# A change to a kernel

A Trainium2 kernel in raw Bass for eight cores. Each change is traced through the code before it is run; then its result is given, and at the end why.

## The inputs

From the reference program:

~~~python
kernel_name = 'mk_seq_postln_d1_jaxref_1024_6555d8'
def setup_inputs(seed: int = 0):
    np.random.seed(seed)
    _w = jnp.asarray
    def _L0_attn_setup():
        import jax, jax.numpy as jnp
        import numpy as np
        B, S, D, H = (2, 2048, 1024, 16)
        HD = D // H
        key = jax.random.key(seed)
        k1, k2, k3 = jax.random.split(key, 3)
        x = jax.random.normal(k1, (B, S, D), dtype=jnp.float32)
        c_attn_kernel = 0.02 * jax.random.normal(k2, (3 * D, D), dtype=jnp.float32)
        c_attn_bias = jnp.zeros((3 * D,), dtype=jnp.float32)
        c_proj_kernel = 0.02 * jax.random.normal(k3, (D, D), dtype=jnp.float32)
        c_proj_bias = jnp.zeros((D,), dtype=jnp.float32)
        return {'hidden_states': x, 'c_attn_kernel': c_attn_kernel, 'c_attn_bias': c_attn_bias, 'c_proj_kernel': c_proj_kernel, 'c_proj_bias': c_proj_bias}
    _L0_attn_in = _L0_attn_setup()
    def _L0_ffn_setup():
        import jax, jax.numpy as jnp
        import numpy as np
        N_EMBD = 1024
        N_STATE = 4096
        key = jax.random.key(seed)
        k_x, k_w1, k_b1, k_w2, k_b2 = jax.random.split(key, 5)
        x = jax.random.normal(k_x, (4, 2048, N_EMBD), dtype=jnp.float32)
        w1 = jax.random.normal(k_w1, (N_EMBD, N_STATE), dtype=jnp.float32) * (1.0 / np.sqrt(N_EMBD))
        b1 = jax.random.normal(k_b1, (N_STATE,), dtype=jnp.float32) * 0.02
        w2 = jax.random.normal(k_w2, (N_STATE, N_EMBD), dtype=jnp.float32) * (1.0 / np.sqrt(N_STATE))
        b2 = jax.random.normal(k_b2, (N_EMBD,), dtype=jnp.float32) * 0.02
        return {'x': x, 'w1': w1, 'b1': b1, 'w2': w2, 'b2': b2}
    _L0_ffn_in = _L0_ffn_setup()
    _d = {
        "L0_attn_hidden_states": _L0_attn_in["hidden_states"],
        "L0_attn_c_attn_kernel": _L0_attn_in["c_attn_kernel"],
        "L0_attn_c_attn_bias": _L0_attn_in["c_attn_bias"],
        "L0_attn_c_proj_kernel": _L0_attn_in["c_proj_kernel"],
        "L0_attn_c_proj_bias": _L0_attn_in["c_proj_bias"],
        "L0_ffn_w1": _L0_ffn_in["w1"],
        "L0_ffn_b1": _L0_ffn_in["b1"],
        "L0_ffn_w2": _L0_ffn_in["w2"],
        "L0_ffn_b2": _L0_ffn_in["b2"],
    }
    _x0 = _d["L0_attn_hidden_states"]
    _d["L0_attn_hidden_states"] = jax.random.normal(jax.random.fold_in(jax.random.key(seed), 1), (8, 4096, 1024), dtype=_x0.dtype)
    del _x0
    return _d
~~~

## The kernel

This version passes the check below.

~~~python
import numpy as np
import ml_dtypes
from collections import deque
import concourse.bass as bass
import concourse.mybir as mybir
from concourse.bass_utils import run_bass_kernel_spmd
F32 = mybir.dt.float32
BF16 = mybir.dt.bfloat16
AF = mybir.ActivationFunctionType
ALU = mybir.AluOpType
AX = mybir.AxisListType
S = 4096
D = 1024
FF = 4096
NPAIR = 8
NG = 8
QB = 512
NKT = 32
TB = 256
NB = S // TB
EPS = 1e-5
class Lane:
    def __init__(self, nc, eng, name):
        self.eng = eng
        self.sem = nc.alloc_semaphore("s_" + name)
        self.count = 0
        self.items = []
        self.fuse = name in ("act", "dve")
    def put(self, emit, *after, mark=True):
        if mark:
            self.count += 1
        self.items.append((emit, after, (self.sem, 1) if mark else None))
        return (self.sem, self.count) if mark else None
    def dma(self, slot, out, in_, *after):
        slot.value += 16
        self.items.append(
            (lambda e=self.eng: e.dma_start(out=out, in_=in_), after, (slot.sem, 16))
        )
        return (slot.sem, slot.value)
    def run(self):
        seen = {}
        for emit, after, inc in self.items:
            waits = {}
            for tok in after:
                if tok is None:
                    continue
                sem, val = tok
                if seen.get(sem, 0) >= val:
                    continue
                waits[sem] = max(waits.get(sem, 0), val)
            for sem, val in waits.items():
                seen[sem] = val
            todo = list(waits.items())
            held = todo.pop() if (todo and self.fuse) else None
            for sem, val in todo:
                self.eng.wait_ge(sem, val)
            done = emit()
            first, last = done if isinstance(done, tuple) else (done, done)
            if held is not None:
                first.wait_op(held[0], held[1], "sem-ge")
            if inc is not None:
                last.then_inc(inc[0], inc[1])
class Slot:
    def __init__(self, nc, name):
        self.sem = nc.alloc_semaphore("d_" + name)
        self.value = 0
def build_nc():
    nc = bass.Bass("TRN2", target_bir_lowering=False)
    def din(name, shape):
        return nc.dram_tensor(name, shape, F32, kind="ExternalInput").ap()
    x_d = din("x", [S, D])
    xb_d = din("xb", [NG, 128, 8 * QB])
    wqk_d = din("wqk", [NPAIR, 128, 2048])
    wv_d = din("wv", [4, 128, 2048])
    wp_d = din("wp", [D, D])
    w1_d = din("w1", [D, FF])
    w2_d = din("w2", [FF, D])
    bqk_d = din("bqk", [128, 16])
    bv_d = din("bv", [1, D])
    bp_d = din("bp", [1, D])
    b1_d = din("b1", [128, 32])
    b2_d = din("b2", [1, D])
    out_d = nc.dram_tensor("out", [S, D], F32, kind="ExternalOutput").ap()
    attn_d = nc.dram_tensor("attn_s", [128, NPAIR, S], BF16, kind="Internal").ap()
    den_d = nc.dram_tensor("den_s", [3, 1024], F32, kind="Internal").ap()
    rec_d = nc.dram_tensor("rec_s", [3, 1024], F32, kind="Internal").ap()
    idb_d = nc.inline_tensor(np.eye(128, dtype=np.float32).astype(ml_dtypes.bfloat16), "idb")
    tri = (np.arange(128)[None, :] >= np.arange(128)[:, None]).astype(np.float32)
    tri_d = nc.inline_tensor(tri.astype(ml_dtypes.bfloat16), "tri")
    def sb(name, cols, dt, parts=128):
        return nc.alloc_sbuf_tensor(name, [parts, cols], dt).ap()
    idb = sb("idb_s", 128, BF16)
    tri_s = sb("tri_s", 128, BF16)
    ones = sb("ones", 128, BF16)
    bqk = sb("bqk_s", 16, F32)
    b1 = sb("b1_s", 32, F32)
    stat = sb("stat", 512, F32)
    cb = sb("cb", 64, F32)
    wide = sb("wide", 64, F32)
    lnst = sb("lnst", 256, F32)
    cexp = sb("cexp", 4, F32)
    bvb = sb("bvb", D, F32)
    wpT = sb("wpT", 8 * 1024, BF16)
    bigA = sb("xT", 8 * S, BF16)
    bigB = sb("qkv", 4 * S + 2 * 32 * 260, BF16)
    bigC = sb("work", 27 * 1024, BF16)
    xT = bigA
    w1 = bigA
    q2 = [bigB[:, S * i : S * i + S] for i in range(2)]
    k2 = [bigB[:, 2 * S + S * i : 2 * S + S * i + S] for i in range(2)]
    va = [bigB[:, 4 * S + 8320 * i : 4 * S + 8320 * i + 8320] for i in range(2)]
    w2 = bigB[:, 0 : 32 * 1024]
    c_at = [0]
    def cut(cols, dt=BF16):
        n = cols * (2 if dt == F32 else 1)
        a = bigC[:, c_at[0] : c_at[0] + n]
        c_at[0] += n
        assert c_at[0] <= 27 * 1024, c_at[0]
        return a.bitcast(F32) if dt == F32 else a
    wqk = [cut(2048) for _ in range(2)]
    wv = [cut(2048) for _ in range(2)]
    pbuf = [cut(1024) for _ in range(5)]
    attU = [cut(1024, F32) for _ in range(3)]
    rb = [cut(1024, F32) for _ in range(2)]
    attC = [cut(512) for _ in range(2)]
    sq = [cut(512) for _ in range(2)]
    c_at[0] = 0
    xbuf = [cut(2048, F32) for _ in range(3)]
    atb = [cut(2048) for _ in range(2)]
    x2T = [cut(2048) for _ in range(2)]
    x2b = cut(2048)
    hbuf = [cut(TB) for _ in range(4)]
    bpb = cut(D, F32)
    b2b = cut(D, F32)
    PS = nc.alloc_psum_tensor("ps", [128, 4096], F32).ap()
    def bank(i):
        return PS[:, 512 * i : 512 * i + 512]
    pe = Lane(nc, nc.tensor, "pe")
    act = Lane(nc, nc.scalar, "act")
    dve = Lane(nc, nc.vector, "dve")
    pool = Lane(nc, nc.gpsimd, "pool")
    sp = Lane(nc, nc.sync, "sp")
    t, v, sc, gp = nc.tensor, nc.vector, nc.scalar, nc.gpsimd
    slots = {}
    def slot(name):
        if name not in slots:
            slots[name] = Slot(nc, name)
        return slots[name]
    ld_x = [None] * NG
    ld_qk = {}
    ld_v = {}
    ld_qk[0] = pool.dma(slot("wqk0"), wqk[0], wqk_d[0])
    ld_x[0] = pool.dma(slot("x0"), xT.rearrange("p (f g c) -> p f g c", f=8, g=NG)[:, :, 0, :],
                       xb_d[0].rearrange("p (f c) -> p f c", f=8))
    ld_v[0] = pool.dma(slot("wv0"), wv[0], wv_d[0])
    for g in range(1, NG):
        ld_x[g] = pool.dma(slot(f"x{g}"), xT.rearrange("p (f g c) -> p f g c", f=8, g=NG)[:, :, g, :],
                           xb_d[g].rearrange("p (f c) -> p f c", f=8))
        if g == 1:
            ld_qk[1] = pool.dma(slot("wqk1"), wqk[1], wqk_d[1])
    ld_v[1] = pool.dma(slot("wv1"), wv[1], wv_d[1])
    ld_wp = pool.dma(slot("wp"), wpT.rearrange("p (k c) -> p k c", k=8),
                     wp_d.rearrange("(k p) c -> p k c", p=128))
    ld_bqk = sp.dma(slot("bqk"), bqk, bqk_d)
    ld_tri = sp.dma(slot("tri"), tri_s, tri_d.ap())
    ld_bv = sp.dma(slot("bv"), bvb, bv_d.broadcast_to([128, D]))
    ld_idb = sp.dma(slot("idb"), idb, idb_d.ap())
    ld_b1 = sp.dma(slot("b1"), b1, b1_d)
    t_ones = dve.put(lambda: v.memset(ones, 1.0))
    t_va = [dve.put(lambda i=i: v.memset(
        va[i].rearrange("p (a c) -> p a c", c=65)[:, :, 64:65], 1.0)) for i in range(2)]
    t_cexp = dve.put(lambda: v.memset(cexp, -0.5))
    gb_free = [None, None]
    gb_next = [0]
    def gbank():
        i = gb_next[0]
        gb_next[0] = 1 - i
        return i
    t_qk = {}
    t_cb = {}
    t_v = {}
    wqk_done = {}
    wv_done = {}
    q2_done = {}
    va_done = {}
    sq_free = [None, None]
    sq_next = [0]
    t_rd = {}
    t_kmn = {}
    def qk_steps(p, qi, g):
        st = {}
        w = wqk[p % 2]
        def step(fc):
            def go():
                if fc == 0:
                    st["b"] = gbank()
                b = st["b"]
                last = fc == 7
                tok = pe.put(
                    lambda: t.matmul(
                        bank(4 + b),
                        w[:, 1024 * qi + 128 * fc : 1024 * qi + 128 * fc + 128],
                        xT[:, S * fc + QB * g : S * fc + QB * g + QB],
                        start=fc == 0, stop=last),
                    *((gb_free[b], ld_qk[p], ld_x[g]) if fc == 0 else ()), mark=last)
                if last:
                    dst = (q2 if qi == 0 else k2)[p % 2][:, QB * g : QB * g + QB]
                    ev = dve.put(
                        lambda: v.tensor_scalar(
                            dst, bank(4 + b), bqk[:, 8 * qi + p : 8 * qi + p + 1], None, ALU.add),
                        tok, ld_bqk, q2_done.get(p - 2))
                    gb_free[b] = ev
                    t_qk[p, qi, g] = ev
                    wqk_done[p] = tok
            return go
        return [(1.0, step(fc)) for fc in range(8)]
    def norm_steps(p, qi, g):
        def square():
            i = sq_next[0]
            sq_next[0] = 1 - i
            src = (q2 if qi == 0 else k2)[p % 2][:, QB * g : QB * g + QB]
            tsq = dve.put(lambda: v.tensor_mul(sq[i], src, src), t_qk[p, qi, g], sq_free[i])
            st["i"], st["t"] = i, tsq
        def summed():
            i, b = st["i"], gbank()
            tok = pe.put(lambda: t.matmul(bank(4 + b), ones, sq[i], start=True, stop=True),
                         st["t"], t_ones, gb_free[b])
            sq_free[i] = tok
            c = 16 * p + 8 * qi + g
            ev = dve.put(lambda: v.reduce_max(stat[:, c : c + 1], bank(4 + b), axis=AX.X), tok)
            gb_free[b] = ev
            t_rd[p, qi, g] = ev
        st = {}
        return square, summed
    def bound(p, g):
        kc = 16 * p + 8 + g
        qc = 16 * p + g
        m = 128 + 8 * p + g
        if g == 0:
            t_kmn[p, g] = dve.put(
                lambda: v.tensor_scalar_mul(stat[:, m : m + 1], stat[:, kc : kc + 1], -0.0625),
                t_rd[p, 1, g])
        else:
            t_kmn[p, g] = dve.put(
                lambda: v.scalar_tensor_tensor(
                    stat[:, m : m + 1], stat[:, kc : kc + 1], -0.0625, stat[:, m - 1 : m],
                    ALU.mult, ALU.min),
                t_rd[p, 1, g], t_kmn[p, g - 1])
        t_cb[p, g] = dve.put(
            lambda: v.scalar_tensor_tensor(
                cb[:, 8 * p + g : 8 * p + g + 1], stat[:, qc : qc + 1], -0.0625,
                stat[:, m : m + 1], ALU.mult, ALU.add),
            t_kmn[p, g], t_rd[p, 0, g])
    def qk_block(p, g):
        sq0, sm0 = norm_steps(p, 0, g)
        sq1, sm1 = norm_steps(p, 1, g)
        def fin():
            sm1()
            bound(p, g)
        out = qk_steps(p, 0, g)
        out.append((0.0, sq0))
        kst = qk_steps(p, 1, g)
        out += kst[:6]
        out.append((1.0, sm0))
        out += kst[6:]
        out.append((0.0, sq1))
        return out, [(1.0, fin)]
    def v_steps(vp, a):
        st = {}
        w = wv[vp % 2]
        def step(h):
            def go():
                if h == 0:
                    st["b"] = gbank()
                b = st["b"]
                tok = None
                for fc in (2 * h, 2 * h + 1):
                    last = fc == 7
                    tok = pe.put(
                        lambda fc=fc, last=last: t.matmul(
                            bank(4 + b)[:, 0:256],
                            xT[:, S * fc + 128 * a : S * fc + 128 * a + 128],
                            w[:, 256 * fc : 256 * fc + 256],
                            start=fc == 0, stop=last),
                        *((gb_free[b], ld_v[vp], ld_x[a // 4]) if fc == 0 else ()), mark=last)
                if h == 3:
                    ev = dve.put(
                        lambda: v.tensor_tensor(
                            va[vp % 2].rearrange("p (a h c) -> p a h c", a=NKT, h=4)[:, a, :, 0:64],
                            bank(4 + b)[:, 0:256].rearrange("p (h c) -> p h c", h=4),
                            bvb[:, 256 * vp : 256 * vp + 256].rearrange("p (h c) -> p h c", h=4),
                            ALU.add),
                        tok, ld_bv, t_va[vp % 2], va_done.get(vp - 2))
                    gb_free[b] = ev
                    t_v[vp, a] = ev
                    wv_done[vp] = tok
            return go
        return [(1.0, step(h)) for h in range(4)]
    def joined(blocks):
        out, tail = [], []
        for work, nxt in blocks:
            out += work[:4] + tail + work[4:]
            tail = nxt
        return out + tail
    def qkv0(g):
        work, tail = qk_block(0, g)
        for a in range(4 * g, 4 * g + 4):
            vs = v_steps(0, a)
            if a == 4 * g:
                vs = vs[:2] + tail + vs[2:]
            work += vs
        return work
    def next_steps(p):
        out = []
        if p + 1 < NPAIR:
            out += joined([qk_block(p + 1, g) for g in range(NG)])
        tiles = {1: (1, 0, 32), 2: (2, 0, 16), 3: (2, 16, 32), 4: (3, 0, 16), 5: (3, 16, 32)}
        if p in tiles:
            vp, lo, hi = tiles[p]
            vs = [s for a in range(lo, hi) for s in v_steps(vp, a)]
            out = vs + out
        return out
    units = [(p, g, j) for p in range(NPAIR) for g in range(NG) for j in range(4 * g + 4)]
    NU = len(units)
    t_st = {}
    t_ex = {}
    t_pv = {}
    uev_tok = [None, None]
    attU_free = [None] * 3
    rb_free = [None] * 2
    attC_free = [None] * 2
    wide_free = [None] * 3
    t_attn = {}
    def first_col(g, j):
        return max(0, 128 * (j - 4 * g))
    def put_scores(i):
        p, g, j = units[i]
        c0 = first_col(g, j)
        u = i % 2
        def go():
            a = b = None
            for h in range(2):
                b = t.matmul(
                    PS[:, 1024 * u + 512 * h + c0 : 1024 * u + 512 * h + 512],
                    k2[p % 2][64 * h : 64 * h + 64, 128 * j : 128 * j + 128],
                    q2[p % 2][64 * h : 64 * h + 64, QB * g + c0 : QB * g + QB],
                    start=True, stop=True)
                a = a or b
            return a, b
        t_st[i] = pe.put(go, t_ex.get(i - 2), t_qk[p, 0, g], t_qk[p, 1, g])
    def put_exp(i):
        p, g, j = units[i]
        c0 = first_col(g, j)
        u = i % 2
        pb = pbuf[i % 5].rearrange("p (h c) -> p h c", h=2)[:, :, c0:]
        ps = PS[:, 1024 * u : 1024 * u + 1024].rearrange("p (h c) -> p h c", h=2)[:, :, c0:]
        tok = act.put(
            lambda: sc.activation(pb, ps, AF.Exp, bias=cb[:, 8 * p + g : 8 * p + g + 1], scale=0.125),
            t_cb[p, g], t_pv.get(i - 5), t_st[i])
        t_ex[i] = tok
        if j < 4 * g:
            return tok
        def mask():
            a = b = None
            for h in range(2):
                q = pbuf[i % 5][:, 512 * h + c0 : 512 * h + c0 + 128]
                b = v.tensor_tensor(q, q, tri_s, ALU.mult)
                a = a or b
            return a, b
        return dve.put(mask, tok, ld_tri)
    t_p = {}
    def put_values(i):
        p, g, j = units[i]
        c0 = first_col(g, j)
        last = j == 4 * g + 3
        for h in range(2):
            hd = 2 * (p % 2) + h
            tok = pe.put(
                lambda h=h, hd=hd: t.matmul(
                    PS[0:65, 3072 + 512 * h + c0 : 3584 + 512 * h],
                    va[(p // 2) % 2][:, 260 * j + 65 * hd : 260 * j + 65 * hd + 65],
                    pbuf[i % 5][:, 512 * h + c0 : 512 * h + 512],
                    start=j == 0, stop=last),
                t_p[i], t_v[p // 2, j], uev_tok[h] if j == 0 else None, mark=h == 1 or last)
            if last:
                n = (NG * p + g) % 3
                uev_tok[h] = dve.put(
                    lambda h=h, n=n: v.tensor_copy(
                        attU[n][0:65, 512 * h : 512 * h + 512],
                        PS[0:65, 3072 + 512 * h : 3584 + 512 * h]),
                    tok, attU_free[n])
        t_pv[i] = tok
        if last:
            q2_done[p] = tok
            va_done[p // 2] = tok
    def tail_a(p, g):
        n = (NG * p + g) % 3
        st = sp.dma(slot(f"da{n}"), den_d[n : n + 1, :], attU[n][64:65, 0:1024], *uev_tok, wide_free[n])
        return sp.dma(slot(f"db{n}"), wide[:, 16 * n : 16 * n + 8],
                      den_d[n : n + 1, :].rearrange("o (q c) -> (o q) c", q=128), st)
    def tail_b(p, g, ldw):
        k = NG * p + g
        n = k % 3
        rc = dve.put(lambda: v.reciprocal(wide[:, 16 * n + 8 : 16 * n + 16], wide[:, 16 * n : 16 * n + 8]),
                     ldw, wide_free[n])
        st = sp.dma(slot(f"dc{n}"), rec_d[n : n + 1, :].rearrange("o (q c) -> (o q) c", q=128),
                    wide[:, 16 * n + 8 : 16 * n + 16], rc)
        wide_free[n] = st
        bc = sp.dma(slot(f"dd{k % 2}"), rb[k % 2][0:64, :], rec_d[n : n + 1, :].broadcast_to([64, 1024]),
                    st, rb_free[k % 2])
        for h in range(2):
            nm = pool.put(
                lambda h=h: gp.tensor_tensor(
                    attC[k % 2][64 * h : 64 * h + 64, :], attU[n][0:64, 512 * h : 512 * h + 512],
                    rb[k % 2][0:64, 512 * h : 512 * h + 512], ALU.mult),
                bc, attC_free[k % 2])
        attU_free[n] = nm
        rb_free[k % 2] = nm
        attC_free[k % 2] = sp.dma(slot(f"at{k % 2}"), attn_d[:, p, QB * g : QB * g + QB], attC[k % 2], nm)
        t_attn[p, g] = attC_free[k % 2]
    for c, go in qkv0(0):
        go()
    fill = deque()
    credit = [0.0]
    rate = [0.0]
    def run_fill(all_=False):
        while fill and (all_ or credit[0] >= fill[0][0]):
            c, go = fill.popleft()
            credit[0] -= c
            go()
        if all_:
            credit[0] = 0.0
    waiting = deque()
    tails = deque()
    loads_done = {}
    put_scores(0)
    for i, (p, g, j) in enumerate(units):
        if j == 0:
            if p == 0:
                run_fill(all_=True)
                if g + 1 < NG:
                    fill.extend(qkv0(g + 1))
                    rate[0] = 34.0 / (4 * g + 3)
                else:
                    fill.extend(next_steps(0))
                    rate[0] = sum(c for c, _ in fill) / 28.0
            elif g == 0:
                run_fill(all_=True)
                if p + 1 < NPAIR and p + 1 not in ld_qk:
                    ld_qk[p + 1] = pool.dma(slot(f"wqk{(p + 1) % 2}"), wqk[(p + 1) % 2], wqk_d[p + 1],
                                            wqk_done[p - 1])
                if p in (2, 4):
                    vp = p // 2 + 1
                    ld_v[vp] = pool.dma(slot(f"wv{vp % 2}"), wv[vp % 2], wv_d[vp], wv_done[vp - 2])
                fill.extend(next_steps(p))
                rate[0] = sum(c for c, _ in fill) / 138.0
        if p == 0 and g == NG - 1 and j == 28:
            run_fill(all_=True)
        if i + 1 < NU:
            if units[i + 1][0] != p:
                run_fill(all_=True)
            elif p == 0 and units[i + 1][1] != g:
                run_fill(all_=True)
            put_scores(i + 1)
        t_p[i] = put_exp(i)
        credit[0] += rate[0]
        run_fill()
        waiting.append(i)
        hold = 3 if units[waiting[0]][2] == 0 and i + 1 < NU else 2
        while waiting and i - waiting[0] >= hold:
            k = waiting.popleft()
            put_values(k)
            kp, kg, kj = units[k]
            if kj == 4 * kg + 3:
                tails.append((i, kp, kg, tail_a(kp, kg)))
            hold = 2
        while tails and i - tails[0][0] >= 9:
            _, kp, kg, ldw = tails.popleft()
            tail_b(kp, kg, ldw)
    while waiting:
        k = waiting.popleft()
        put_values(k)
        kp, kg, kj = units[k]
        if kj == 4 * kg + 3:
            tails.append((0, kp, kg, tail_a(kp, kg)))
    end_pe = t_pv[NU - 1]
    end_uev = uev_tok[1]
    while tails:
        _, kp, kg, ldw = tails.popleft()
        tail_b(kp, kg, ldw)
    end_pool = rb_free[(NPAIR * NG - 1) % 2]
    xT_free = wqk_done[NPAIR - 1]
    ld_w1 = [pool.dma(slot(f"w1_{f}"), w1[:, FF * f : FF * f + FF], w1_d[128 * f : 128 * f + 128, :],
                      xT_free, wv_done[3]) for f in range(8)]
    free_b = [q2_done[6], q2_done[7]]
    ld_w2 = []
    for c in range(16):
        lo = 2048 * c
        need = end_pe if (lo // S) % 2 == 1 or lo >= 4 * S else q2_done[6]
        ld_w2.append(pool.dma(
            slot(f"w2_{c}"), w2[:, lo : lo + 2048].rearrange("p (k c) -> p k c", k=2),
            w2_d[256 * c : 256 * c + 256, :].rearrange("(k p) c -> p k c", p=128), need))
    ld_bp = sp.dma(slot("bp"), bpb, bp_d.broadcast_to([128, D]), end_pool, end_pe, attC_free[0], attC_free[1])
    ld_b2 = sp.dma(slot("b2"), b2b, b2_d.broadcast_to([128, D]))
    t_x = {}
    t_at = {}
    st_out = {}
    t_atfree = {}
    t_xT = {}
    x2T_free = {}
    def load_block(b):
        if b >= NB:
            return
        n = b % 3
        t_x[b] = sp.dma(slot(f"xr{n}"), xbuf[n].rearrange("p (c f) -> p c f", c=2),
                        x_d[TB * b : TB * b + TB, :].rearrange("(c p) f -> p c f", p=128),
                        st_out.get(b - 3), *((end_pool, end_pe) if b < 3 else ()))
        t_at[b] = sp.dma(slot(f"ar{b % 2}"), atb[b % 2].rearrange("p (k c) -> p k c", k=8),
                         attn_d[:, :, TB * b : TB * b + TB],
                         t_attn[NPAIR - 1, b // 2], t_attn[NPAIR - 2, b // 2], t_atfree.get(b - 2))
    load_block(0)
    load_block(1)
    pj_free = [uev_tok[0], uev_tok[1]]
    pj_next = [0]
    t_y = {}
    t_pre = {}
    t_x2 = {}
    t_x2b = {}
    x2b_free = [None, None]
    def add_bias(b):
        n = b % 3
        for c in range(2):
            t_pre[b, c] = pool.put(
                lambda c=c: gp.tensor_tensor(
                    xbuf[n][:, 1024 * c : 1024 * c + 1024], xbuf[n][:, 1024 * c : 1024 * c + 1024],
                    bpb, ALU.add),
                t_x[b], ld_bp)
    def norm_of(b, c, which, after):
        n = b % 3
        o = 64 * which + 32 * c
        y = xbuf[n][:, 1024 * c : 1024 * c + 1024]
        bs = [dve.put(lambda h=h: v.bn_stats(lnst[:, o + 6 * h : o + 6 * h + 6],
                                             y[:, 512 * h : 512 * h + 512]), after[h]) for h in range(2)]
        ag = dve.put(lambda: v.bn_aggr(lnst[:, o + 12 : o + 14], lnst[:, o : o + 12]), *bs)
        ve = dve.put(lambda: v.tensor_scalar_add(lnst[:, o + 14 : o + 15], lnst[:, o + 13 : o + 14], EPS), ag)
        rs = pool.put(lambda: gp.tensor_tensor(lnst[:, o + 16 : o + 17], lnst[:, o + 14 : o + 15],
                                               cexp[:, 0:1], ALU.pow), ve, t_cexp)
        nm = dve.put(lambda: v.scalar_tensor_tensor(
            lnst[:, o + 17 : o + 18], lnst[:, o + 12 : o + 13], -1.0, lnst[:, o + 16 : o + 17],
            ALU.mult, ALU.mult), rs)
        return lnst[:, o + 16 : o + 17], lnst[:, o + 17 : o + 18], nm
    def proj_steps(b):
        n = b % 3
        out = []
        for c in range(2):
            for oh in range(2):
                st = {}
                def step(k, c=c, oh=oh, st=st):
                    def go():
                        if k == 0:
                            st["b"] = pj_next[0]
                            pj_next[0] = 1 - pj_next[0]
                        u = st["b"]
                        tok = pe.put(
                            lambda: t.matmul(
                                bank(6 + u), atb[b % 2][:, 256 * k + 128 * c : 256 * k + 128 * c + 128],
                                wpT[:, 1024 * k + 512 * oh : 1024 * k + 512 * oh + 512],
                                start=k == 0, stop=k == 7),
                            *((pj_free[u], t_at[b], ld_wp) if k == 0 else ()), mark=k == 7)
                        if k == 7:
                            y = xbuf[n][:, 1024 * c + 512 * oh : 1024 * c + 512 * oh + 512]
                            pj_free[u] = t_y[b, c, oh] = dve.put(
                                lambda: v.tensor_tensor(y, bank(6 + u), y, ALU.add), tok, t_pre[b, c])
                            t_atfree[b] = tok
                            if oh == 1:
                                norm1(b, c)
                    return go
                out += [(1.0, step(k)) for k in range(8)]
        return out
    def norm1(b, c):
        n = b % 3
        scl, sft, nm = norm_of(b, c, 0, [t_y[b, c, 0], t_y[b, c, 1]])
        y = xbuf[n][:, 1024 * c : 1024 * c + 1024]
        t_x2b[b, c] = dve.put(
            lambda: v.tensor_scalar(x2b[:, 1024 * c : 1024 * c + 1024], y, scl, sft, ALU.mult, ALU.add),
            nm, x2b_free[c])
        aff = dve.put(lambda: v.tensor_scalar(y, y, scl, sft, ALU.mult, ALU.add), nm, t_x2b[b, c])
        t_x2[b, c] = pool.put(lambda: gp.tensor_tensor(y, y, b2b, ALU.add), aff, ld_b2)
    def turn_steps(b):
        out = []
        for c in range(2):
            def go(c=c):
                u = pj_next[0]
                pj_next[0] = 1 - u
                pb = bank(6 + u).bitcast(BF16)
                def turns():
                    r = a = None
                    for f in range(8):
                        r = t.transpose(pb[:, 128 * f : 128 * f + 128],
                                        x2b[:, 1024 * c + 128 * f : 1024 * c + 128 * f + 128], idb)
                        a = a or r
                    return a, r
                tok = pe.put(turns, t_x2b[b, c], pj_free[u], ld_idb)
                x2b_free[c] = tok
                pj_free[u] = t_xT[b, c] = dve.put(
                    lambda: v.tensor_copy(
                        x2T[b % 2].rearrange("p (f c) -> p f c", f=8)[:, :, 128 * c : 128 * c + 128],
                        pb.rearrange("p (f c) -> p f c", f=8)),
                    tok, x2T_free.get(b - 2))
            out.append((2.0, go))
        return out
    f1_free = [gb_free[0], gb_free[1]]
    t_f1 = {}
    t_h = {}
    h_free = [None] * 4
    f2_free = [None] * 4
    f2_free[0] = f2_free[1] = t_ex[NU - 2]
    f2_free[2] = f2_free[3] = t_ex[NU - 1]
    def put_f1(ui):
        b, hc = divmod(ui, 32)
        def go():
            r = a = None
            for f in range(8):
                r = t.matmul(bank(4 + ui % 2)[:, 0:TB],
                             w1[:, FF * f + 128 * hc : FF * f + 128 * hc + 128],
                             x2T[b % 2][:, TB * f : TB * f + TB], start=f == 0, stop=f == 7)
                a = a or r
            return a, r
        t_f1[ui] = pe.put(go, f1_free[ui % 2], t_xT[b, 0], t_xT[b, 1], *(ld_w1 if ui == 0 else ()))
        x2T_free[b] = t_f1[ui]
        f1_free[ui % 2] = t_h[ui] = act.put(
            lambda: sc.activation(hbuf[ui % 4], bank(4 + ui % 2)[:, 0:TB], AF.Gelu, bias=b1[:, hc : hc + 1]),
            t_f1[ui], h_free[ui % 4], ld_b1)
    def put_f2(ui):
        b, hc = divmod(ui, 32)
        def go():
            r = a = None
            for c in range(2):
                for oh in range(2):
                    r = t.matmul(bank(2 * c + oh), hbuf[ui % 4][:, 128 * c : 128 * c + 128],
                                 w2[:, 1024 * hc + 512 * oh : 1024 * hc + 512 * oh + 512],
                                 start=hc == 0, stop=hc == 31)
                    a = a or r
            return a, r
        tok = pe.put(go, t_h[ui], ld_w2[hc // 2], *(f2_free if hc == 0 else ()))
        h_free[ui % 4] = tok
        return tok
    def finish(b, tok):
        n = b % 3
        sts = []
        for c in range(2):
            ys = []
            for oh in range(2):
                y = xbuf[n][:, 1024 * c + 512 * oh : 1024 * c + 512 * oh + 512]
                f2_free[2 * c + oh] = dve.put(
                    lambda c=c, oh=oh, y=y: v.tensor_tensor(y, bank(2 * c + oh), y, ALU.add),
                    tok, t_x2[b, c])
                ys.append(f2_free[2 * c + oh])
            sts.append(ys)
        fin = []
        for c in range(2):
            scl, sft, nm = norm_of(b, c, 1, sts[c])
            y = xbuf[n][:, 1024 * c : 1024 * c + 1024]
            fin.append(dve.put(
                lambda y=y, scl=scl, sft=sft: v.tensor_scalar(y, y, scl, sft, ALU.mult, ALU.add), nm))
        st_out[b] = sp.dma(slot(f"st{n}"), out_d[TB * b : TB * b + TB, :].rearrange("(c p) f -> p c f", p=128),
                           xbuf[n].rearrange("p (c f) -> p c f", c=2), *fin)
    add_bias(0)
    for c, go in proj_steps(0):
        go()
    load_block(2)
    add_bias(1)
    for c, go in turn_steps(0):
        go()
    pending_end = []
    extra = deque()
    credit = 0.0
    put_f1(0)
    put_f1(1)
    for ui in range(32 * NB):
        b, hc = divmod(ui, 32)
        if hc == 0 and b + 1 < NB:
            extra.extend(proj_steps(b + 1))
        if hc == 20 and b + 1 < NB:
            extra.extend(turn_steps(b + 1))
        if hc == 2 and b + 2 < NB:
            add_bias(b + 2)
        credit += 2.0
        while extra and credit >= extra[0][0]:
            c, go = extra.popleft()
            credit -= c
            go()
        if not extra:
            credit = 0.0
        tok = put_f2(ui)
        if ui + 2 < 32 * NB:
            put_f1(ui + 2)
        if hc == 31:
            finish(b, tok)
            load_block(b + 3)
    for name, s_ in slots.items():
        if name.startswith("st"):
            sp.items.append((lambda: None, ((s_.sem, s_.value),), None))
    with nc.Block() as blk:
        @blk.tensor
        def _(eng):
            pe.run()
        @blk.scalar
        def _(eng):
            act.run()
        @blk.vector
        def _(eng):
            dve.run()
        @blk.gpsimd
        def _(eng):
            pool.run()
        @blk.sync
        def _(eng):
            sp.run()
    return nc
def make_in_maps(inputs, n_cores=8):
    x = np.ascontiguousarray(inputs["L0_attn_hidden_states"])
    wqkv = np.asarray(inputs["L0_attn_c_attn_kernel"])
    bqkv = np.asarray(inputs["L0_attn_c_attn_bias"])
    c = np.ascontiguousarray
    shared = {
        "wqk": c(wqkv[: 2 * D].reshape(2, 8, 128, 8, 128).transpose(1, 4, 0, 3, 2)).reshape(8, 128, 2048),
        "wv": c(wqkv[2 * D :].reshape(4, 256, 8, 128).transpose(0, 3, 2, 1)).reshape(4, 128, 2048),
        "wp": c(np.asarray(inputs["L0_attn_c_proj_kernel"]).T),
        "w1": c(inputs["L0_ffn_w1"]),
        "w2": c(inputs["L0_ffn_w2"]),
        "bqk": c(bqkv[: 2 * D].reshape(16, 128).T),
        "bv": c(bqkv[2 * D :]).reshape(1, D),
        "bp": c(inputs["L0_attn_c_proj_bias"]).reshape(1, D),
        "b1": c(np.asarray(inputs["L0_ffn_b1"]).reshape(32, 128).T),
        "b2": c(inputs["L0_ffn_b2"]).reshape(1, D),
    }
    maps = []
    for i in range(n_cores):
        xb = c(x[i].reshape(NG, QB, 8, 128).transpose(0, 3, 2, 1)).reshape(NG, 128, 8 * QB)
        maps.append(dict(shared, x=c(x[i]), xb=xb))
    return maps
def kernel(**inputs):
    n_cores = 8
    nc = build_nc()
    in_maps = make_in_maps(inputs, n_cores)
    res = run_bass_kernel_spmd(nc, in_maps, core_ids=list(range(n_cores)))
    return np.stack([r["out"] for r in res.results], axis=0)
~~~

## The check

Each version is built for the chip and then run in the instruction-level simulator with its race detector on. The run must end, and the outputs must be finite and agree with the reference within bounds. A version can fail by a data race, a semaphore race, a deadlock, NaN or inf, wrong values, a read of memory that it has not written, or a refusal by the build. The simulator fills memory that was never written with NaN and refuses most reads of bytes that still belong to an earlier tile.

## Change 1, to the kernel above

~~~diff
--- before.py
+++ after.py
@@ -106,9 +106,10 @@
     bigC = sb("work", 27 * 1024, BF16)
     xT = bigA
     w1 = bigA
-    q2 = [bigB[:, S * i : S * i + S] for i in range(2)]
-    k2 = [bigB[:, 2 * S + S * i : 2 * S + S * i + S] for i in range(2)]
-    va = [bigB[:, 4 * S + 8320 * i : 4 * S + 8320 * i + 8320] for i in range(2)]
+    HB = 2 * S + 32 * 260
+    q2 = [bigB[:, HB * i : HB * i + S] for i in range(2)]
+    k2 = [bigB[:, HB * i + S : HB * i + 2 * S] for i in range(2)]
+    va = [bigB[:, HB * i + 2 * S : HB * i + HB] for i in range(2)]
     w2 = bigB[:, 0 : 32 * 1024]
     c_at = [0]
     def cut(cols, dt=BF16):
@@ -125,13 +126,18 @@
     attC = [cut(512) for _ in range(2)]
     sq = [cut(512) for _ in range(2)]
     c_at[0] = 0
-    xbuf = [cut(2048, F32) for _ in range(3)]
-    atb = [cut(2048) for _ in range(2)]
-    x2T = [cut(2048) for _ in range(2)]
+    xbuf = [cut(2048, F32)]
     x2b = cut(2048)
+    x2T = [cut(2048)]
+    xbuf.append(cut(2048, F32))
+    atb = [None, cut(2048)]
+    x2T.append(cut(2048))
+    xbuf.append(cut(2048, F32))
+    b2b = cut(D, F32)
+    c_at[0] = 24 * 1024
     hbuf = [cut(TB) for _ in range(4)]
-    bpb = cut(D, F32)
-    b2b = cut(D, F32)
+    atb[0] = cut(2048)
+    bpb = bvb
     PS = nc.alloc_psum_tensor("ps", [128, 4096], F32).ap()
     def bank(i):
         return PS[:, 512 * i : 512 * i + 512]
@@ -149,12 +155,19 @@
     ld_x = [None] * NG
     ld_qk = {}
     ld_v = {}
-    ld_qk[0] = pool.dma(slot("wqk0"), wqk[0], wqk_d[0])
-    ld_x[0] = pool.dma(slot("x0"), xT.rearrange("p (f g c) -> p f g c", f=8, g=NG)[:, :, 0, :],
-                       xb_d[0].rearrange("p (f c) -> p f c", f=8))
+    xTv = xT.rearrange("p (f g c) -> p f g c", f=8, g=NG)
+    pool.dma(slot("wqk0"), wqk[0][:, 0:1024], wqk_d[0][:, 0:1024])
+    first_x = []
+    for f in range(0, 8, 2):
+        first_x += [pool.dma(slot(f"x0_{f}"), xTv[:, f : f + 2, 0, :],
+                             xb_d[0][:, QB * f : QB * f + 2 * QB].rearrange("p (f c) -> p f c", f=2)), None]
+        if f == 2:
+            ld_qk[0] = pool.dma(slot("wqk0b"), wqk[0][:, 1024:2048], wqk_d[0][:, 1024:2048])
+    ld_q0 = (slots["wqk0"].sem, 16)
+    ld_x[0] = first_x[6]
     ld_v[0] = pool.dma(slot("wv0"), wv[0], wv_d[0])
     for g in range(1, NG):
-        ld_x[g] = pool.dma(slot(f"x{g}"), xT.rearrange("p (f g c) -> p f g c", f=8, g=NG)[:, :, g, :],
+        ld_x[g] = pool.dma(slot(f"x{g}"), xTv[:, :, g, :],
                            xb_d[g].rearrange("p (f c) -> p f c", f=8))
         if g == 1:
             ld_qk[1] = pool.dma(slot("wqk1"), wqk[1], wqk_d[1])
@@ -202,7 +215,9 @@
                         w[:, 1024 * qi + 128 * fc : 1024 * qi + 128 * fc + 128],
                         xT[:, S * fc + QB * g : S * fc + QB * g + QB],
                         start=fc == 0, stop=last),
-                    *((gb_free[b], ld_qk[p], ld_x[g]) if fc == 0 else ()), mark=last)
+                    *((gb_free[b], ld_q0 if (p, qi) == (0, 0) else ld_qk[p], ld_x[g] if g else None)
+                      if fc == 0 else ()),
+                    *((first_x[fc],) if g == 0 else ()), mark=last)
                 if last:
                     dst = (q2 if qi == 0 else k2)[p % 2][:, QB * g : QB * g + QB]
                     ev = dve.put(
@@ -413,11 +428,148 @@
                 lambda h=h: gp.tensor_tensor(
                     attC[k % 2][64 * h : 64 * h + 64, :], attU[n][0:64, 512 * h : 512 * h + 512],
                     rb[k % 2][0:64, 512 * h : 512 * h + 512], ALU.mult),
-                bc, attC_free[k % 2])
+                bc, attC_free[k % 2], t_pre.get((0, 1)))
         attU_free[n] = nm
         rb_free[k % 2] = nm
         attC_free[k % 2] = sp.dma(slot(f"at{k % 2}"), attn_d[:, p, QB * g : QB * g + QB], attC[k % 2], nm)
         t_attn[p, g] = attC_free[k % 2]
+    ld_w1 = []
+    ld_w2 = []
+    def load_w1():
+        for f in range(8):
+            ld_w1.append(pool.dma(
+                slot(f"w1_{f}"), w1[:, FF * f : FF * f + FF], w1_d[128 * f : 128 * f + 128, :],
+                wqk_done[NPAIR - 1], wv_done[3]))
+    def load_w2(lo, hi, *after):
+        for c in range(lo, hi):
+            ld_w2.append(pool.dma(
+                slot(f"w2_{c}"), w2[:, 2048 * c : 2048 * c + 2048].rearrange("p (k c) -> p k c", k=2),
+                w2_d[256 * c : 256 * c + 256, :].rearrange("(k p) c -> p k c", p=128), *after))
+    ld_vec = {}
+    block_mem = [None, (), ()]
+    t_x = {}
+    t_at = {}
+    st_out = {}
+    t_atfree = {}
+    t_xT = {}
+    x2T_free = {}
+    def load_block(b):
+        if b >= NB:
+            return
+        n = b % 3
+        if b == 0:
+            ld_vec["bp"] = sp.dma(slot("bp"), bpb, bp_d.broadcast_to([128, D]), t_v[3, NKT - 1])
+            block_mem[0] = (wqk_done[NPAIR - 1], wqk_done[NPAIR - 2], wv_done[2], wv_done[3])
+        t_x[b] = sp.dma(slot(f"xr{n}"), xbuf[n].rearrange("p (c f) -> p c f", c=2),
+                        x_d[TB * b : TB * b + TB, :].rearrange("(c p) f -> p c f", p=128),
+                        st_out.get(b - 3), *(block_mem[n] if b < 3 else ()))
+        t_at[b] = sp.dma(slot(f"ar{b % 2}"), atb[b % 2].rearrange("p (k c) -> p k c", k=8),
+                         attn_d[:, :, TB * b : TB * b + TB],
+                         t_attn[NPAIR - 1, b // 2], t_attn[NPAIR - 2, b // 2], t_atfree.get(b - 2),
+                         *(block_mem[1] if b == 1 else ()))
+    pj_free = [None, None]
+    pj_next = [0]
+    t_y = {}
+    t_pre = {}
+    t_x2 = {}
+    t_aff = {}
+    t_x2b = {}
+    x2b_free = [None, None]
+    def add_bias(b):
+        n = b % 3
+        for c in range(2):
+            t_pre[b, c] = pool.put(
+                lambda c=c: gp.tensor_tensor(
+                    xbuf[n][:, 1024 * c : 1024 * c + 1024], xbuf[n][:, 1024 * c : 1024 * c + 1024],
+                    bpb, ALU.add),
+                t_x[b], ld_vec["bp"])
+    def norm_of(b, c, which, after):
+        n = b % 3
+        o = 64 * which + 32 * c
+        y = xbuf[n][:, 1024 * c : 1024 * c + 1024]
+        bs = [dve.put(lambda h=h: v.bn_stats(lnst[:, o + 6 * h : o + 6 * h + 6],
+                                             y[:, 512 * h : 512 * h + 512]), after[h]) for h in range(2)]
+        ag = dve.put(lambda: v.bn_aggr(lnst[:, o + 12 : o + 14], lnst[:, o : o + 12]), *bs)
+        ve = dve.put(lambda: v.tensor_scalar_add(lnst[:, o + 14 : o + 15], lnst[:, o + 13 : o + 14], EPS), ag)
+        rs = pool.put(lambda: gp.tensor_tensor(lnst[:, o + 16 : o + 17], lnst[:, o + 14 : o + 15],
+                                               cexp[:, 0:1], ALU.pow), ve, t_cexp)
+        nm = dve.put(lambda: v.scalar_tensor_tensor(
+            lnst[:, o + 17 : o + 18], lnst[:, o + 12 : o + 13], -1.0, lnst[:, o + 16 : o + 17],
+            ALU.mult, ALU.mult), rs)
+        return lnst[:, o + 16 : o + 17], lnst[:, o + 17 : o + 18], nm
+    def proj_steps(b, early=False):
+        n = b % 3
+        out = []
+        for c in range(2):
+            for oh in range(2):
+                st = {}
+                def step(k, c=c, oh=oh, st=st):
+                    def go():
+                        if k == 0:
+                            if early:
+                                st["b"] = gbank()
+                            else:
+                                st["b"] = pj_next[0]
+                                pj_next[0] = 1 - pj_next[0]
+                        u = st["b"]
+                        out_bank, held = (bank(4 + u), gb_free) if early else (bank(6 + u), pj_free)
+                        tok = pe.put(
+                            lambda: t.matmul(
+                                out_bank, atb[b % 2][:, 256 * k + 128 * c : 256 * k + 128 * c + 128],
+                                wpT[:, 1024 * k + 512 * oh : 1024 * k + 512 * oh + 512],
+                                start=k == 0, stop=k == 7),
+                            *((held[u], t_at[b], ld_wp) if k == 0 else ()), mark=k == 7)
+                        if k == 7:
+                            y = xbuf[n][:, 1024 * c + 512 * oh : 1024 * c + 512 * oh + 512]
+                            held[u] = t_y[b, c, oh] = dve.put(
+                                lambda: v.tensor_tensor(y, out_bank, y, ALU.add), tok, t_pre[b, c])
+                            t_atfree[b] = tok
+                            if oh == 1:
+                                norm1(b, c)
+                    return go
+                out += [(1.0, step(k)) for k in range(8)]
+        return out
+    def norm1(b, c):
+        n = b % 3
+        scl, sft, nm = norm_of(b, c, 0, [t_y[b, c, 0], t_y[b, c, 1]])
+        y = xbuf[n][:, 1024 * c : 1024 * c + 1024]
+        t_x2b[b, c] = dve.put(
+            lambda: v.tensor_scalar(x2b[:, 1024 * c : 1024 * c + 1024], y, scl, sft, ALU.mult, ALU.add),
+            nm, x2b_free[c])
+        aff = dve.put(lambda: v.tensor_scalar(y, y, scl, sft, ALU.mult, ALU.add), nm, t_x2b[b, c])
+        t_aff[b, c] = aff
+        if b > 0:
+            add_b2(b, c)
+    def add_b2(b, c):
+        y = xbuf[b % 3][:, 1024 * c : 1024 * c + 1024]
+        t_x2[b, c] = pool.put(lambda: gp.tensor_tensor(y, y, b2b, ALU.add), t_aff[b, c], ld_vec["b2"])
+    def turn_steps(b, early=False):
+        out = []
+        for c in range(2):
+            def go(c=c):
+                if early:
+                    u = gbank()
+                    pb, held = bank(4 + u).bitcast(BF16), gb_free
+                else:
+                    u = pj_next[0]
+                    pj_next[0] = 1 - u
+                    pb, held = bank(6 + u).bitcast(BF16), pj_free
+                def turns():
+                    r = a = None
+                    for f in range(8):
+                        r = t.transpose(pb[:, 128 * f : 128 * f + 128],
+                                        x2b[:, 1024 * c + 128 * f : 1024 * c + 128 * f + 128], idb)
+                        a = a or r
+                    return a, r
+                tok = pe.put(turns, t_x2b[b, c], held[u], ld_idb)
+                x2b_free[c] = tok
+                held[u] = t_xT[b, c] = dve.put(
+                    lambda: v.tensor_copy(
+                        x2T[b % 2].rearrange("p (f c) -> p f c", f=8)[:, :, 128 * c : 128 * c + 128],
+                        pb.rearrange("p (f c) -> p f c", f=8)),
+                    tok, x2T_free.get(b - 2))
+            out.append((2.0, go))
+        return out
     for c, go in qkv0(0):
         go()
     fill = deque()
@@ -428,11 +580,10 @@
             c, go = fill.popleft()
             credit[0] -= c
             go()
-        if all_:
+        if all_ or not fill:
             credit[0] = 0.0
     waiting = deque()
     tails = deque()
-    loads_done = {}
     put_scores(0)
     for i, (p, g, j) in enumerate(units):
         if j == 0:
@@ -454,6 +605,15 @@
                     ld_v[vp] = pool.dma(slot(f"wv{vp % 2}"), wv[vp % 2], wv_d[vp], wv_done[vp - 2])
                 fill.extend(next_steps(p))
                 rate[0] = sum(c for c, _ in fill) / 138.0
+            if p == NPAIR - 1 and g == 0:
+                load_w1()
+            if p == NPAIR - 1 and g == 1:
+                load_w2(0, 8, q2_done[NPAIR - 2])
+            if p == NPAIR - 1 and g == 4:
+                load_block(0)
+                add_bias(0)
+                fill.extend(proj_steps(0, True) + turn_steps(0, True))
+                rate[0] = 0.45
         if p == 0 and g == NG - 1 and j == 28:
             run_fill(all_=True)
         if i + 1 < NU:
@@ -484,131 +644,19 @@
         if kj == 4 * kg + 3:
             tails.append((0, kp, kg, tail_a(kp, kg)))
     end_pe = t_pv[NU - 1]
-    end_uev = uev_tok[1]
     while tails:
         _, kp, kg, ldw = tails.popleft()
         tail_b(kp, kg, ldw)
     end_pool = rb_free[(NPAIR * NG - 1) % 2]
-    xT_free = wqk_done[NPAIR - 1]
-    ld_w1 = [pool.dma(slot(f"w1_{f}"), w1[:, FF * f : FF * f + FF], w1_d[128 * f : 128 * f + 128, :],
-                      xT_free, wv_done[3]) for f in range(8)]
-    free_b = [q2_done[6], q2_done[7]]
-    ld_w2 = []
-    for c in range(16):
-        lo = 2048 * c
-        need = end_pe if (lo // S) % 2 == 1 or lo >= 4 * S else q2_done[6]
-        ld_w2.append(pool.dma(
-            slot(f"w2_{c}"), w2[:, lo : lo + 2048].rearrange("p (k c) -> p k c", k=2),
-            w2_d[256 * c : 256 * c + 256, :].rearrange("(k p) c -> p k c", p=128), need))
-    ld_bp = sp.dma(slot("bp"), bpb, bp_d.broadcast_to([128, D]), end_pool, end_pe, attC_free[0], attC_free[1])
-    ld_b2 = sp.dma(slot("b2"), b2b, b2_d.broadcast_to([128, D]))
-    t_x = {}
-    t_at = {}
-    st_out = {}
-    t_atfree = {}
-    t_xT = {}
-    x2T_free = {}
-    def load_block(b):
-        if b >= NB:
-            return
-        n = b % 3
-        t_x[b] = sp.dma(slot(f"xr{n}"), xbuf[n].rearrange("p (c f) -> p c f", c=2),
-                        x_d[TB * b : TB * b + TB, :].rearrange("(c p) f -> p c f", p=128),
-                        st_out.get(b - 3), *((end_pool, end_pe) if b < 3 else ()))
-        t_at[b] = sp.dma(slot(f"ar{b % 2}"), atb[b % 2].rearrange("p (k c) -> p k c", k=8),
-                         attn_d[:, :, TB * b : TB * b + TB],
-                         t_attn[NPAIR - 1, b // 2], t_attn[NPAIR - 2, b // 2], t_atfree.get(b - 2))
-    load_block(0)
+    load_w2(8, 16, end_pe)
+    block_mem[1] = block_mem[2] = (end_pool, end_pe)
+    ld_vec["b2"] = sp.dma(slot("b2"), b2b, b2_d.broadcast_to([128, D]), end_pool, end_pe)
     load_block(1)
-    pj_free = [uev_tok[0], uev_tok[1]]
-    pj_next = [0]
-    t_y = {}
-    t_pre = {}
-    t_x2 = {}
-    t_x2b = {}
-    x2b_free = [None, None]
-    def add_bias(b):
-        n = b % 3
-        for c in range(2):
-            t_pre[b, c] = pool.put(
-                lambda c=c: gp.tensor_tensor(
-                    xbuf[n][:, 1024 * c : 1024 * c + 1024], xbuf[n][:, 1024 * c : 1024 * c + 1024],
-                    bpb, ALU.add),
-                t_x[b], ld_bp)
-    def norm_of(b, c, which, after):
-        n = b % 3
-        o = 64 * which + 32 * c
-        y = xbuf[n][:, 1024 * c : 1024 * c + 1024]
-        bs = [dve.put(lambda h=h: v.bn_stats(lnst[:, o + 6 * h : o + 6 * h + 6],
-                                             y[:, 512 * h : 512 * h + 512]), after[h]) for h in range(2)]
-        ag = dve.put(lambda: v.bn_aggr(lnst[:, o + 12 : o + 14], lnst[:, o : o + 12]), *bs)
-        ve = dve.put(lambda: v.tensor_scalar_add(lnst[:, o + 14 : o + 15], lnst[:, o + 13 : o + 14], EPS), ag)
-        rs = pool.put(lambda: gp.tensor_tensor(lnst[:, o + 16 : o + 17], lnst[:, o + 14 : o + 15],
-                                               cexp[:, 0:1], ALU.pow), ve, t_cexp)
-        nm = dve.put(lambda: v.scalar_tensor_tensor(
-            lnst[:, o + 17 : o + 18], lnst[:, o + 12 : o + 13], -1.0, lnst[:, o + 16 : o + 17],
-            ALU.mult, ALU.mult), rs)
-        return lnst[:, o + 16 : o + 17], lnst[:, o + 17 : o + 18], nm
-    def proj_steps(b):
-        n = b % 3
-        out = []
-        for c in range(2):
-            for oh in range(2):
-                st = {}
-                def step(k, c=c, oh=oh, st=st):
-                    def go():
-                        if k == 0:
-                            st["b"] = pj_next[0]
-                            pj_next[0] = 1 - pj_next[0]
-                        u = st["b"]
-                        tok = pe.put(
-                            lambda: t.matmul(
-                                bank(6 + u), atb[b % 2][:, 256 * k + 128 * c : 256 * k + 128 * c + 128],
-                                wpT[:, 1024 * k + 512 * oh : 1024 * k + 512 * oh + 512],
-                                start=k == 0, stop=k == 7),
-                            *((pj_free[u], t_at[b], ld_wp) if k == 0 else ()), mark=k == 7)
-                        if k == 7:
-                            y = xbuf[n][:, 1024 * c + 512 * oh : 1024 * c + 512 * oh + 512]
-                            pj_free[u] = t_y[b, c, oh] = dve.put(
-                                lambda: v.tensor_tensor(y, bank(6 + u), y, ALU.add), tok, t_pre[b, c])
-                            t_atfree[b] = tok
-                            if oh == 1:
-                                norm1(b, c)
-                    return go
-                out += [(1.0, step(k)) for k in range(8)]
-        return out
-    def norm1(b, c):
-        n = b % 3
-        scl, sft, nm = norm_of(b, c, 0, [t_y[b, c, 0], t_y[b, c, 1]])
-        y = xbuf[n][:, 1024 * c : 1024 * c + 1024]
-        t_x2b[b, c] = dve.put(
-            lambda: v.tensor_scalar(x2b[:, 1024 * c : 1024 * c + 1024], y, scl, sft, ALU.mult, ALU.add),
-            nm, x2b_free[c])
-        aff = dve.put(lambda: v.tensor_scalar(y, y, scl, sft, ALU.mult, ALU.add), nm, t_x2b[b, c])
-        t_x2[b, c] = pool.put(lambda: gp.tensor_tensor(y, y, b2b, ALU.add), aff, ld_b2)
-    def turn_steps(b):
-        out = []
-        for c in range(2):
-            def go(c=c):
-                u = pj_next[0]
-                pj_next[0] = 1 - u
-                pb = bank(6 + u).bitcast(BF16)
-                def turns():
-                    r = a = None
-                    for f in range(8):
-                        r = t.transpose(pb[:, 128 * f : 128 * f + 128],
-                                        x2b[:, 1024 * c + 128 * f : 1024 * c + 128 * f + 128], idb)
-                        a = a or r
-                    return a, r
-                tok = pe.put(turns, t_x2b[b, c], pj_free[u], ld_idb)
-                x2b_free[c] = tok
-                pj_free[u] = t_xT[b, c] = dve.put(
-                    lambda: v.tensor_copy(
-                        x2T[b % 2].rearrange("p (f c) -> p f c", f=8)[:, :, 128 * c : 128 * c + 128],
-                        pb.rearrange("p (f c) -> p f c", f=8)),
-                    tok, x2T_free.get(b - 2))
-            out.append((2.0, go))
-        return out
+    load_block(2)
+    add_b2(0, 0)
+    add_b2(0, 1)
+    add_bias(1)
+    pj_free[0], pj_free[1] = uev_tok
     f1_free = [gb_free[0], gb_free[1]]
     t_f1 = {}
     t_h = {}
@@ -665,14 +713,6 @@
                 lambda y=y, scl=scl, sft=sft: v.tensor_scalar(y, y, scl, sft, ALU.mult, ALU.add), nm))
         st_out[b] = sp.dma(slot(f"st{n}"), out_d[TB * b : TB * b + TB, :].rearrange("(c p) f -> p c f", p=128),
                            xbuf[n].rearrange("p (c f) -> p c f", c=2), *fin)
-    add_bias(0)
-    for c, go in proj_steps(0):
-        go()
-    load_block(2)
-    add_bias(1)
-    for c, go in turn_steps(0):
-        go()
-    pending_end = []
     extra = deque()
     credit = 0.0
     put_f1(0)
~~~

### Trace

1. Hunks in order.
- `bigB` is recut into halves of `HB` = 8192 + 8320 = 16512 columns, each holding `q2[i]`, `k2[i]`, `va[i]`.
- The second-phase cuts of `bigC` move; `bpb` aliases `bvb`.
- The first loads split: `wqk0`, `wqk0b`, `x0_0`, `x0_2`, `x0_4`, `x0_6`.
- `qk_steps` waits on `ld_q0` and `first_x[fc]`.
- The Pool multiply in `tail_b` gains `t_pre.get((0, 1))`.
- The second-phase functions move up; `early` uses banks 4/5; `add_b2` is split from `norm1`.
- `credit` resets when `fill` is empty.
- At p=7: `load_w1` (g=0), `load_w2(0, 8)` (g=1), block 0 with projection and transposes (g=4).
- The epilogue gets new waits; the block-0 prologue goes.

2. Column map of `bigC` (bf16 columns). First phase: `wqk` 0–4096, `wv` 4096–8192, `pbuf` 8192–13312, `attU` 13312–15360, 15360–17408, 17408–19456, `rb` 19456–21504, 21504–23552, `attC[0]` 23552–24064, `attC[1]` 24064–24576, `sq` 24576–25600. Second phase: `xbuf[0]` 0–4096, `x2b` 4096–6144, `x2T[0]` 6144–8192, `xbuf[1]` 8192–12288, `atb[1]` 12288–14336, `x2T[1]` 14336–16384, `xbuf[2]` 16384–20480, `b2b` 20480–22528, `hbuf` 24576–25600, `atb[0]` 25600–27648. The last end equals 27·1024, so the assert holds. `atb[0]` aliases nothing and `attC` is no longer aliased, so dropping the `attC_free` waits opens nothing.

3. First loads. `first_x` is [x0_0, None, x0_2, None, x0_4, None, x0_6, None]; x0_f writes chunks f and f+1, and the matmul at `fc` = f waits on it before `fc` = f+1 issues. `slot("wqk0")` reaches 16 with the q half; `ld_q0` matches it. The k half uses `wqk0b`, waited on at (0, 1). The reload for p+1=2 on `wqk0` goes to 32 after `wqk_done[0]`, a PE token behind both waits. `v_steps` waits only on x0_6, but `qkv0(0)` has put the q matmuls, with all four waits, earlier on PE. Closed.

4. `w2` chunks 0–7 cover `bigB` 0–16384, inside half 0: `q2[0]`, `k2[0]`, `va[0]` (8192–16512). Is half 0 dead at p=7? p=7 reads `q2[1]`, `k2[1]` and `va[(7 // 2) % 2]` = `va[1]`; p=6 reads `q2[0]`, `k2[0]`, `va[1]`; `va[0]` was last read at p=5. `q2_done[6]` is set by `put_values` of (6, 7, 31), traced at unit (7, 0, 1), before g=1. It follows the last p=6 scores on PE; the Trainium skill, "PSUM — Partial Sum Buffer", states that matmuls complete in program order. The DVE squares of `q2[0]`/`k2[0]` precede their `summed` matmuls, earlier still. Chunks 8–15 wait on `end_pe`. Closed by those two tokens.

5. `load_w1` at (7, 0, 0): `xT` was last read by the matmuls behind `wqk_done[7]` and `wv_done[3]`; the fill was flushed before `put_scores` of p=7, so both hold final tokens. The eight `w1` and eight `w2` DMAs wait only on earlier PE tokens, so Pool does not close a cycle.

6. Block 0 at (7, 4, 0). `bpb` overwrites `bvb` after `t_v[3, 31]`, the last DVE reader. `xbuf[0]` overwrites `wqk` after `wqk_done[6]`, `wqk_done[7]`. `t_at[0]` needs `t_attn[7, 0]`: units of g=0 end 4 units in, its tail is queued at unit 6 and `tail_b` runs at unit 15, while g=4 starts at unit 4+8+12+16 = 40, so the key exists. Stores of lower p are covered, since each `at` store's multiply waited on the prior store of that parity. `x2b` (old `wv[0]`) and `x2T[0]` (old `wv[1]`) are written by DVE after `t_y`, which follows `t_pre`, `t_x[0]` and so `wv_done[2]`, `wv_done[3]`.

7. Does the early fill finish? Cost 32·1 + 2·2 = 36; units left from g=4: 20+24+28+32 = 104; 104·0.45 = 46.8. It empties near unit 80 of 104, so `t_aff[0, c]` and `t_xT[0, c]` exist before `add_b2(0, c)` and `put_f1(0)`. Banks 4/5 pass through `gb_free`; one group is open at a time, and `f1_free` copies the final `gb_free`. `pj_free` takes `uev_tok` for banks 6/7. `ld_vec["bp"]` is set before `add_bias(0)`, `ld_vec["b2"]` before `add_b2`. The added wait in `tail_b` names an earlier Pool token.

8. `load_block(1)`. `xbuf[1]` and `atb[1]` overwrite `pbuf` and the first half of `attU[0]` (13312–14336), after `end_pool` and `end_pe`. `end_pe` follows the exp and mask writers. `end_pool` is the h=1 multiply of k=63, after `bc`, whose chain `rc` ← `ldw` ← `da0` covers the DMA read of `attU[0]` row 64 (63 % 3 = 0). Earlier multiplies and `da1`, `da2` lie before it on Pool. `xbuf[2]` and `b2b` over `attU[1]`, `attU[2]` and `rb` use the same tokens; the `dd` loads were waited on by the multiplies.

9. Are the two multiplies of k=63 both covered by the h=1 token? h=0 reads `attU[0]` fp32 0–512, columns 13312–14336, which `atb[1]` overwrites. Both run on Pool and read input partitions 0–63; `attC_free`, which `t_at[1]` waits on as `t_attn[7, 0]`, is an older store. The Trainium skill, "GPSIMD Engine Reference", warns that Q7 cores do not synchronise across instructions, but each core finishes its share of one instruction before the next, and completion needs all eight cores. So h=1 complete implies h=0's shares complete.

10. `x2T[1]` (14336–16384) overlaps `attU[0]` second half and `attU[1]` first half. Its DVE write for b=1 waits on the transposes ← `t_x2b[1, c]` ← `t_y[1]` ← `t_pre[1]` ← `t_x[1]` ← `end_pool`. Ordered. `hbuf` over `sq`: Gelu waits on `t_f1`, a PE token after the last `summed` matmul, which waited on the last square.

11. `add_b2(0, c)` reads `y` after `t_aff[0, c]`; `t_x2b[0, c]`, the other reader, precedes `aff`. `finish(0)` waits on `t_x2[0, c]`. `load_block(2)`: `t_at[2]` waits on `t_atfree[0]`, the last projection matmul reading `atb[0]`, and reuses `ar0` only after value 16 was consumed. `add_bias(1)` follows `load_block(1)`. In `lnst`, c=0 and c=1 of block 0 use offsets 0 and 32; block 1 reuses them after the chain through `end_pool`.

12. Deadlock check at g=4: the first projection matmul (credit reaches 1 three units in) waits on `gb_free`, `t_at[0]` and `ld_wp`, whose own waits name earlier traced tokens only. `t_y` waits on `t_pre`, behind Pool items traced earlier. Every wait points backward in trace order. The credit reset only changes pacing; each flush point is unchanged. No engine or operand kind is new: Pool touches SBUF only, and casting DMAs stay on Pool. Five semaphores are added (`wqk0b`, four `x0_f`, less `x0`: net four), below the 256 on the core, of which some are reserved.

13. Weighing. No fault was followed to a failure. The riskiest new accesses are the early `w2` write over half 0 of `bigB`, closed by `load_w2(0, 8, q2_done[NPAIR - 2])`, and the `atb[1]` load over `attU[0]`, closed by `*(block_mem[1] if b == 1 else ())`. The version is expected to pass; a race through an indirect token chain is the remaining risk.

Verdict before the run: it passes the check (chance of passing: 77 in 100).

### Result

The version failed with a data race.

~~~text
RaceCondition: Serialization hazard (Pool instruction with Q7 core 0 writing SBUF partitions 64-79 then Pool instruction with Q7 core 4 writing SBUF partitions 64-79): the earlier instruction is Pool instruction #169 and engine Pool is only synchronized with Pool instructions through #167 when the current instruction issues; two Q7 cores both reading, or both writing, the same 16 SBUF partitions at the same time can corrupt data and hang the Pool engine (seen on trn2 hardware). Make the Pool engine wait for the earlier instruction's completion before it issues the current one.
Earlier instruction:
I-20279 :  PL TensorTensor out=[dt.bfloat16@work_set+1793024:[[27648, 64], [1, 512]]] in=[dt.float32@work_set+7168:[[13824, 64], [1, 512]], dt.float32@work_set+10240:[[13824, 64], [1, 512]]] op=AluOpType.mult  update:S[s_pool]++1
Current instruction:
I-20281 :  PL TensorTensor out=[dt.float32@lnst_set+16:[[256, 128], [1, 1]]] in=[dt.float32@lnst_set+14:[[256, 128], [1, 1]], dt.float32@cexp_set:[[4, 128], [1, 1]]] op=AluOpType.pow  update:S[s_pool]++1
~~~

## Trying a fix

The message sets a `tail_b` multiply against the `ALU.pow` of `norm_of`. Output offset 1793024 is 64·27648 + 23552: partition 64 of `attC[0]`. Inputs at fp32 7168 and 10240 are the second halves of `attU[0]` and `rb[0]`, so this is h=1 with k divisible by 6; at the early projection that is k=60. Cores count from the operand's start partition: core 0 writes 64-79 there, core 4 writes them in the 128-partition pow. The pow waits on `ve, t_cexp`, neither of which follows that multiply. `turn_steps(0, True)` is harmless, but queueing `proj_steps(0, True)` among the tails set this off. The pow must await the latest multiply, held in `rb_free`. The reverse order is closed: `rc` follows `nm` on DVE. `add_bias(0)` and `add_b2` are ordered through SP.

~~~diff
--- before.py
+++ after.py
@@ -493,5 +493,5 @@
         ve = dve.put(lambda: v.tensor_scalar_add(lnst[:, o + 14 : o + 15], lnst[:, o + 13 : o + 14], EPS), ag)
         rs = pool.put(lambda: gp.tensor_tensor(lnst[:, o + 16 : o + 17], lnst[:, o + 14 : o + 15],
-                                               cexp[:, 0:1], ALU.pow), ve, t_cexp)
+                                               cexp[:, 0:1], ALU.pow), ve, t_cexp, *rb_free)
         nm = dve.put(lambda: v.scalar_tensor_tensor(
             lnst[:, o + 17 : o + 18], lnst[:, o + 12 : o + 13], -1.0, lnst[:, o + 16 : o + 17],
~~~

`rb_free` holds the newest multiply token of each parity when either early pow is traced, and `run` keeps the larger. Pool therefore waits for the h=1 write before issuing the pow, for both values of c. The tokens are earlier Pool items, so no cycle or new semaphore arises; in the second phase the wait is already satisfied. A different fault hidden behind this first report remains possible, but the recounted Pool pairs are ordered, so passing is likely. Chance of passing: 86 in 100.

The patched version passed the check.

The run confirms that the added `*rb_free` orders both early pows behind the multiplies, which cures the fault; the patched version was not run on a chip. All of the change is kept. Only the overlap of each early pow with a running multiply is given up. SP orders `add_bias(0)` only behind earlier multiplies; `t_pre.get((0, 1))` holds later ones behind it. No other place needs mending.

## Why change 1 failed

The rule comes from the message: two Q7 cores must not both write, or both read, the same 16 partitions at once. Here the two writes are to different tensors. It reports corruption and hangs on trn2. The Trainium skill, "GPSIMD Engine Reference", confirms that consecutive Pool instructions are no barrier. In the kernel before change 1 every 128-partition Pool compute instruction followed `t_x[0]`, which waited on `end_pool`, so all `tail_b` multiplies had completed.

The trace in hindsight. No step examined the Pool neighbours of the early `rs`. Step 12 said "No engine or operand kind is new: Pool touches SBUF only", and asked nothing about order between Pool instructions without shared bytes. Step 11 checked `lnst` only for byte reuse. Step 9 noted that the multiplies "read input partitions 0–63", but not where the h=1 output starts.

Step 7 passed the clue: "The added wait in `tail_b` names an earlier Pool token." That wait orders a multiply behind `add_bias`, which shares no bytes with it. Asking why could have led to the opposite order, multiply then `rs`, which had no wait until the patched version. Step 13 ranked two byte overlaps, over `bigB` and `attU[0]`, as the riskiest new accesses, and the fault was in neither.

Two slips did no harm. In step 6 the tail is queued at unit 5 and runs at unit 14, not 6 and 15. In step 8, `da1` and `da2` are issued on SP, not Pool.

To carry over. When a change moves Pool compute instructions in among others, list each new pair that can overlap in time, in the order in which Pool issues them. Where both write, or both read, the same 16 partitions, count the cores from each operand's start partition. If the cores differ, the later instruction needs an explicit drain between the two, or a wait that follows the earlier one's completion, directly or through a chain. Disjoint bytes do not close the question.
